# A change to a kernel

A Trainium2 kernel in raw Bass for eight cores. Each change is traced through the code before it is run; then its result is given, and at the end why.

## The inputs

The reference program's inputs, by name, type and shape, before any split over the cores:

~~~text
x: float32 [8, 256, 128]
ctx_512: float32 [8, 1601, 64]
L0_xattn_Wq: float32 [128, 128]
L0_xattn_bq: float32 [128]
L0_xattn_Wk: float32 [64, 128]
L0_xattn_bk: float32 [128]
L0_xattn_Wv: float32 [64, 128]
L0_xattn_bv: float32 [128]
L0_xattn_Wo: float32 [128, 128]
L0_xattn_bo: float32 [128]
L0_ffn_gamma1: float32 [128]
L0_ffn_Wq: float32 [128, 128]
L0_ffn_bq: float32 [128]
L0_ffn_Wdown: float32 [128, 64]
L0_ffn_bdown: float32 [64]
L0_ffn_Wup: float32 [64, 256]
L0_ffn_bup: float32 [256]
L0_ffn_Wo: float32 [128, 128]
L0_ffn_bo: float32 [128]
L0_ffn_gamma2: float32 [128]
L0_ffn_Wg: float32 [128, 8]
L0_ffn_bg: float32 [8]
L0_ffn_We: float32 [8, 128, 128]
L1_xattn_Wq: float32 [128, 1024]
L1_xattn_Wk: float32 [64, 1024]
L1_xattn_Wv: float32 [64, 1024]
L1_xattn_Wo: float32 [1024, 128]
L1_xattn_bo: float32 [128]
L1_ffn_w1: float32 [512, 128]
L1_ffn_conv_w: float32 [512, 1, 3]
L1_ffn_conv_b: float32 [512]
L1_ffn_w2: float32 [128, 512]
L2_xattn_Wq: float32 [128, 128]
L2_xattn_bq: float32 [128]
L2_xattn_Wk: float32 [64, 128]
L2_xattn_bk: float32 [128]
L2_xattn_Wv: float32 [64, 128]
L2_xattn_bv: float32 [128]
L2_ffn_macro_w: float32 [128, 4]
L2_ffn_micro_w: float32 [4, 128, 2]
L2_ffn_gate_w: float32 [8, 128, 256]
L2_ffn_up_w: float32 [8, 128, 256]
L2_ffn_down_w: float32 [8, 256, 128]
L3_xattn_Wq: float32 [128, 128]
L3_xattn_Wkv: float32 [256, 64]
L3_xattn_Wo: float32 [128, 128]
L3_ffn_gate_w: float32 [32, 128]
L3_ffn_gate_bias: float32 [32]
L3_ffn_w_gate: float32 [32, 64, 128]
L3_ffn_w_up: float32 [32, 64, 128]
L3_ffn_w_down: float32 [32, 128, 64]
L3_ffn_sh_gate: float32 [128, 128]
L3_ffn_sh_up: float32 [128, 128]
L3_ffn_sh_down: float32 [128, 128]
~~~

## The kernel

This version passes the check below. Parts that the changes do not touch are left out, as marked.

~~~python
import math
from contextlib import ExitStack
import concourse.bass as bass
from concourse import mybir
F32 = mybir.dt.float32
F16 = mybir.dt.float16
BF16 = mybir.dt.bfloat16
ALU = mybir.AluOpType
ACT = mybir.ActivationFunctionType
AX = mybir.AxisListType
P = 128
CORES = 8
B, S, D, DC, LK = 1, 256, 128, 64, 1601
NT = B * S // P
QT = S // P
# ... lines 16 to 39 left out
        first = last = None
        for k, handle in enumerate(sorted(taken, key=lambda h: h.num)):
            first = handle.num if k == 0 or handle.num != last + 1 else first
            last = handle.num
            runs[first] = last
        for first, last in runs.items():
            nc.gpsimd.sem_clear(range(first, last + 1))
        nc.all_engine_barrier()
    def sem(n):
        handle = stack.enter_context(nc.semaphore(f"{name}_{n}"))
        taken.append(handle)
        return handle
    runs = {}
    stack.callback(clear)
    return sem
class Weights:
    def __init__(self, nc, stack, name, sources, views, room):
        self.tile, self.loads, self.each, start = {}, [], {}, 0
        self.nc, self.stack, self.name, self.sources = nc, stack, name, sources
        self.arrived = stack.enter_context(nc.semaphore(f"{name}_weights"))
        for n, src in sources.items():
            shape, parts = views.get(n, (src.shape, [tuple(slice(None) for _ in src.shape)]))
            words = math.prod(shape[1:])
            tile = room[0:shape[0], start:start + words]
            self.tile[n] = tile if len(shape) == 2 else tile.rearrange("p (a b) -> p a b", a=shape[1])
            self.loads += [(self.tile[n][part], src) for part in parts]
            start += words
        self.all = 16 * len(self.loads)
    def tiles(self, *names):
        return [self.tile[n] for n in names]
    def load_each(self, sp, *names):
        for n in names:
            self.each[n] = self.stack.enter_context(self.nc.semaphore(f"{self.name}_{n}_here"))
            sp.dma_start(self.tile[n], self.sources[n]).then_inc(self.each[n], 16)
    def load_part(self, sp, n, key, part):
        self.each[key] = self.stack.enter_context(self.nc.semaphore(f"{self.name}_{key}_here"))
        sp.dma_start(self.tile[n][:, part, :], self.sources[n][:, part, :]).then_inc(self.each[key], 16)
    def load(self, sp):
        for dst, src in self.loads:
# ... lines 79 to 87 stand in the diff
        self.nc, self.g, self.stats, self.xn = nc, g, sb("stats", [P, NT, 6]), sb("xn", [P, NT, D])
        self.stats_done, self.moments_done, self.std_done = sem("stats_done"), sem("moments_done"), sem("std_done")
        self.rstd_done, self.xn_done, self.turned, self.xnT_done = sem("rstd_done"), sem("xn_done"), sem("xn_turned"), sem("xnT_done")
    def by_vector(self, dve):
        nc, g, stats = self.nc, self.g, self.stats
        for t in range(NT):
            nc.vector.bn_stats(stats[:, t, :], g.x[:, t, :]).then_inc(self.stats_done, 1)
        for t in range(NT):
            dve.wait_ge(self.stats_done, t + 1)
            nc.vector.bn_aggr(g.mv[:, t, :], stats[:, t, :]).then_inc(self.moments_done, 1)
        dve.wait_ge(self.std_done, 1)
        nc.vector.reciprocal(g.rstd[:, :], g.std[:, :]).then_inc(self.rstd_done, 1)
        dve.wait_ge(self.rstd_done, 1)
        for t in range(NT):
            nc.vector.tensor_scalar(self.xn[:, t, :], g.x[:, t, :], g.mv[:, t, 0:1], g.rstd[:, t:t + 1], ALU.subtract, ALU.mult).then_inc(self.xn_done, 1)
    def root(self, act):
        nc, g = self.nc, self.g
        act.wait_ge(self.moments_done, NT)
        nc.scalar.activation(g.std[:, :], g.mv[:, :, 1], ACT.Sqrt, bias=g.cols[:, 0:1]).then_inc(self.std_done, 1)
    def turn(self, pe, bank):
        for t in range(NT):
            pe.wait_ge(self.xn_done, t + 1)
            self.nc.tensor.transpose(bank[:, t * P:(t + 1) * P], self.xn[:, t, :], self.g.ident[:, :]).then_inc(self.turned, 1)
    def turned_out(self, act, bank):
        act.wait_ge(self.turned, NT)
        self.nc.scalar.activation(self.g.xnT[:, 0, :], bank[:, 0:S], ACT.Copy).then_inc(self.xnT_done, 1)
class ExpertSplit:
    PARTS, RAW, MOST = 4, 3, 5
    def __init__(self, nc, g, stack, sem, name, w):
        self.nc = nc
        self.raw = [stack.enter_context(nc.sbuf_tensor(f"{name}_raw_w{k}", [P, self.MOST, P], F32)) for k in range(self.RAW)]
        self.jobs = []
        for parts, n in zip([*g.experts["w16"], [g.experts["sel"]]], ("wg", "wu", "wd", "sel")):
            rows_, chunks = w[n].shape[0], w[n].shape[1]
            for k in range(self.PARTS):
                self.jobs.append((w[n], rows_, slice(k * chunks // self.PARTS, (k + 1) * chunks // self.PARTS), parts))
# ... lines 124 to 149 left out
        before = [k for k in range(job) if len(self.jobs[k][3]) == 2]
# ... lines 151 to 158 left out
def small_attention(nc, g, name, w, ahead, scale, experts, first=None):
    H, DH, HG, W = 16, 8, 4, 32
    G, HV, MROW = H // HG, DH + 1, 0
    N = HG * P
    SB, MB, PB = 2, 3, 4
# ... lines 164 to 167 left out
    WIDTHS = [(0, 512), (512, 512), (1024, 512), (1536, LK - 1536)]
    TAIL = len(WIDTHS) - 1
    with ExitStack() as c:
        sem = semaphores(nc, c, name)
        sb = lambda n, s, d=F32: c.enter_context(nc.sbuf_tensor(f"{name}_{n}", s, d))
        pb = lambda n, s: c.enter_context(nc.psum_tensor(f"{name}_{n}", s, F32))
# ... lines 174 to 187 left out
        warm = sb("warm", [P, 1])
        split = ExpertSplit(nc, g, c, sem, name, experts)
        stage = sb("stage", [DC, LK]) if first else None
        ps_s, ps_m = [pb(f"ps_s{i}", [P, 2 * N]) for i in range(SB)], [pb(f"ps_m{i}", [P, 512]) for i in range(MB)]
        ps_o = pb("ps_o", [P, P])
# ... lines 193 to 213 left out
        timed += [(head - 3, dict(kind="Q1", g=0)), (head - 2.9, dict(kind="QD", g=0))]
# ... lines 215 to 225 left out
        for u in range(G * QT):
# ... lines 227 to 229 left out
            q2 = dict(kind="Q2", **f)
# ... lines 231 to 233 left out
            for i, (j, k) in enumerate(pieces):
                timed.append((window + i * KT / len(pieces), dict(kind="M", j=j, piece=k, first=i == 0, **f)))
# ... lines 236 to 246 left out
        incs = {"S": dict(qk=1, ex=1), "PV": dict(pv=1), "M": dict(mm=1, mr=1), "MF": dict(nm=1), "K": {}, "K0": {}, "KD": {}, "KW": {}, "WS": {}, "V": {}, "QA": {},
                "Q1": dict(mj=1, mf=1), "QD": {}, "Q2": dict(mj=1, mf=1),
                "A": dict(ac=1), "TA": {}, "T": dict(mj=1, mf=1, rc=1), "W": dict(mj=1, mf=1), "O": dict(mj=1, mf=1), "B": {}, "E": {}}
        plan = Plan(timed, incs, dict(qk=0, ex=0, pv=PB, mm=0, mr=0, nm=0, mj=0, mf=1, ac=0, rc=0))
        sides = {(op["kind"], op["u"]): op for op in plan.steps if op["kind"] == "Q2"}
        turns = [op for op in plan.steps if op["kind"] in ("S", "K", "V", "QA")]
        for i, op in enumerate(turns):
            op["slot"], op["prior"] = ps_s[i % SB], turns[i - SB] if i >= SB else None
# ... lines 255 to 266 left out
        lent = [op for op in plan.steps if op["kind"] in ("M", "Q1", "Q2", "T", "W", "O")]
        for i, op in enumerate(lent):
            op["bank"], op["before"] = ps_m[i % MB], lent[i - MB] if i >= MB else None
        turn_bank = ps_m[MB - 1]
        def bank_free(engine, op):
            before = op["before"]
            if before and before["kind"] == "M":
# ... lines 274 to 298 left out
        def _(pe):
# ... lines 300 to 317 left out
            def keep_busy(times, bank=ps_m[1]):
                for k in range(times):
                    nc.tensor.matmul(bank[:, 0:P], g.ones[:, :], g.ones[:, :], start=True, stop=True)
# ... lines 321 to 326 left out
            def turn_back(op, bank, groups):
                taken = g.ident[:, :].rearrange("p (h r) -> p h r", r=W)[:, :, 0:HV]
                for gg in groups:
                    r = nc.tensor.matmul(bank[:, gg * HG * HV:(gg + 1) * HG * HV].rearrange("p (h d) -> p h d", d=HV),
                                         acc[:, gg, op["q"] * P:(op["q"] + 1) * P], taken, start=True, stop=True)
                return r
            def emit(op):
# ... lines 334 to 344 left out
                elif k == "PV":
# ... lines 346 to 353 left out
                    for i, t in enumerate(CHUNKS[op["chunk"]]):
                        n = rows(t)
                        for j in range(HG):
                            h0 = (op["g"] * HG + j) * HV
                            r = nc.tensor.matmul(ps_o[W * j:W * j + HV, 0:P], v[0:n, t, h0:h0 + HV],
                                                 prob[0:n, m % PB, i * N + j * P:i * N + (j + 1) * P], start=t == 0, stop=t == KT - 1)
                    r.then_inc(pv, 1)
                elif k == "M":
# ... lines 362 to 372 left out
                    bank, (k0, n) = op["bank"], WIDTHS[op["piece"]]
                    if op["u"] == 0 and op["piece"] == 0:
                        keep_busy(1, bank)
                    for i in range(HG if op["piece"] == TAIL else 1):
                        r = nc.tensor.matmul(bank[:, i * n:(i + 1) * n], q16[:, op["g"], op["j"] + i, op["q"] * P:(op["q"] + 1) * P],
# ... lines 378 to 400 left out
                elif k == "TA":
                    bank_free(pe, op["last"])
                    pe.wait_ge(ac, (G - 1) * QT)
                    turn_back(op, op["last"]["bank"], range(G - 1))
                elif k in ("Q1", "Q2", "T", "W", "O"):
                    bank_free(pe, op)
                    pe.wait_ge(mf, at(op, "mf", 1))
                    if k == "Q1":
# ... lines 409 to 411 left out
                        r = nc.tensor.matmul(op["bank"][:, 0:S], wq[:, op["g"], :], g.xnT[:, 0, :], start=True, stop=True)
                    elif k == "Q2":
                        pe.wait_ge(nm, at(op, "nm"))
                        for j in range(HG):
                            r = nc.tensor.matmul(op["bank"][MROW:MROW + 1, j * P:(j + 1) * P], negm[:, op["par"], j:j + 1], g.ident16[:, :], start=True, stop=True)
                    elif k == "T":
                        pe.wait_ge(ac, op["u"] + 1)
                        r = turn_back(op, op["bank"], range(G) if op["u"] < G * QT - 1 else [G - 1])
                    elif k == "W":
                        r = nc.tensor.transpose(op["bank"][:, 0:P], on[:, op["q"], :], g.ident[:, :])
                    elif k == "O":
                        weights_here(pe, "wo")
                        r = nc.tensor.matmul(op["bank"][:, 0:D], onT[:, op["q"] * P:(op["q"] + 1) * P], wo[:, :], start=True, stop=True)
# ... lines 425 to 427 left out
        def _(act):
            if first:
# ... lines 430 to 432 left out
                nc.scalar.activation(warm[:, :], g.ones[:, 0:1], ACT.Sqrt)
# ... lines 434 to 469 left out
            def emit(op):
                k = op["kind"]
                if k == "S":
# ... lines 473 to 476 left out
                    nc.scalar.activation(prob[0:n, m % PB, 0:width], op["slot"][0:n, 0:width], ACT.Exp).then_inc(ex, 1)
# ... lines 478 to 492 left out
                elif k == "Q1":
                    act.wait_ge(mj, at(op, "mj"))
                    nc.scalar.activation(qneg[:, :], op["bank"][:, 0:S], ACT.Identity, bias=bqn[:, 0:1], scale=g.cols[:, 9:10]).then_inc(qx, 1)
                    nc.scalar.activation(qf[:, 0, :], op["bank"][:, 0:S], ACT.Identity, bias=bqs[:, 0:1], scale=g.cols[:, 1:2]).then_inc(mf, 1)
                elif k == "QA":
                    nc.scalar.activation(warm[:, :], g.cols[:, 0:1], ACT.Exp)
# ... lines 499 to 502 left out
                elif k == "Q2":
                    act.wait_ge(mj, at(op, "mj"))
                    nc.scalar.activation(q16[MROW:MROW + 1, op["g"], :, op["q"] * P:(op["q"] + 1) * P],
                                         op["bank"][MROW:MROW + 1, 0:N].rearrange("p (j q) -> p j q", j=HG), ACT.Copy).then_inc(mf, 1)
                elif k == "E":
                    split.round(act, op["job"])
                elif k == "A":
                    act.wait_ge(pv, at(op, "pv"))
                    nc.scalar.activation(acc[:, op["g"], op["q"] * P:(op["q"] + 1) * P], ps_o[:, 0:P], ACT.Copy).then_inc(ac, 1)
                    if op["u"] == G * QT - 1:
                        root_ready(nc, g)
                elif k == "W":
                    act.wait_ge(mj, at(op, "mj"))
                    nc.scalar.activation(onT[:, op["q"] * P:(op["q"] + 1) * P], op["bank"][:, 0:P], ACT.Copy).then_inc(mf, 1)
            plan.run(emit)
        @block.vector
        def _(dve):
            dve.sem_inc(mf, 1)
            nc.vector.memset(ps_o[:, :], 0.0).then_inc(out_zeroed, 1)
            if first:
                nc.vector.memset(g.ones[:, :], 1.0).then_inc(ones_made, 1)
# ... lines 524 to 556 left out
            def emit(op):
                k = op["kind"]
                if k == "M":
# ... lines 560 to 562 left out
                    bank, n = op["bank"], WIDTHS[op["piece"]][1]
                    if op["piece"] == TAIL:
                        nc.vector.reduce_max(mx[:, op["par"], :, TAIL], bank[:, 0:HG * n].rearrange("p (j n) -> p j n", n=n), AX.X).then_inc(mr, 1)
                    else:
                        nc.vector.reduce_max(mx[:, op["par"], op["j"], op["piece"]:op["piece"] + 1], bank[:, 0:n], AX.X).then_inc(mr, 1)
# ... lines 568 to 573 left out
                elif k == "MF":
                    dve.wait_ge(mr, at(op, "mr"))
                    if op["u"] >= 2:
                        dve.wait_ge(mj, at(sides["Q2", op["u"] - 2], "mj"))
# ... lines 578 to 582 left out
                elif k == "T":
                    dve.wait_ge(mj, at(op, "mj"))
                    heads = op["bank"][:, 0:H * HV].rearrange("p (h r) -> p h r", r=HV)
# ... lines 586 to 589 left out
                elif k == "O":
# ... lines 591 to 593 left out
                    nc.vector.tensor_tensor(g.x[:, op["q"], :], op["bank"][:, 0:D], g.x[:, op["q"], :], ALU.add).then_inc(mf, 1)
# ... lines 595 to 640 left out
                elif k == "E":
                    split.rest(pool, op["job"])
            plan.run(emit)
def wide_attention(nc, g, name, w, ahead, H, HG, DH, scale, combined, biased):
    G = H // HG
    C1 = DC + 1
    N = HG * S
    PAIR = 2 // HG
    PB, SB, MB = 8, 3, 3
    POOLED = 9
    SV = KT - POOLED + 1
    total = B * G
    with ExitStack() as c:
        sem = semaphores(nc, c, name)
        sb = lambda n, s, d=F32: c.enter_context(nc.sbuf_tensor(f"{name}_{n}", s, d))
        pb = lambda n, s: c.enter_context(nc.psum_tensor(f"{name}_{n}", s, F32))
        wq, wk, wv, bo = w.tiles("wq", "wk", "wv", "bo")
        wo = w.tile["wo"] if combined else None
        bq = w.tile["bq"] if biased else None
        wqk = sb("wqk", [P, H, P])
        bqk = sb("bqk", [1, P]) if biased else None
        wvo = sb("wvo", [P, G, D])
        k_a, k_b, v = g.ctx_a, g.ctx_b, g.ctx_v
        q_a, q_b = sb("q_a", [P, 4, N], F16), sb("q_b", [C1, 4, N], F16)
        mx, negm = sb("mx", [P, QT, HG, NP_]), sb("negm", [P, QT, HG], F16)
        prob = sb("prob", [P, PB, N])
        sum_p, sum_v = sb("sum_p", [P, 2, N]), sb("sum_v", [P, 2, N])
        acc = sb("acc", [P, S])
        warm = sb("warm", [P, 1])
        norm = LayerNorm(nc, g, c, sem, name)
        xbo, rec2 = sb("xbo", [P, S]), sb("rec2", [P, QT])
        ps_s, ps_m = [pb(f"ps_s{i}", [P, 512]) for i in range(SB)], [pb(f"ps_m{i}", [P, 512]) for i in range(MB)]
        ps_o, ps_w = pb("ps_o", [P, 512]), pb("ps_w", [P, 512])
        qk, ex, pv, mm, mr, nm = sem("scores"), sem("exped"), sem("pv"), sem("maxmm"), sem("maxed"), sem("negmax")
        mj, mf, qc = sem("side"), sem("side_free"), sem("q_cast")
# ... lines 676 to 682 stand in the diff
            window = base - KT - LEAD
            f = dict(s=s, g=s % G, par=s % 2, par4=s % 4)
            q1, q2 = dict(kind="Q1", **f), dict(kind="Q2", **f)
            timed += [(window - 4.5, dict(kind="F", **f)), (window - 4, q1), (window - 3, dict(kind="Q1D", **f)), (base - LEAD - 0.1, dict(kind="MF", **f)), (base - LEAD + 0.2, q2)]
            pieces = [(j, q, k) for j in range(HG) for k in range(NP_) for q in range(QT)]
            for i, (j, q, k) in enumerate(pieces):
                timed.append((window + i * KT / len(pieces), dict(kind="M", j=j, q=q, piece=k, first=i == 0, queries=q1, **f)))
            for t in range(KT):
                timed.append((base + t - 3, dict(kind="S", t=t, queries=q2, **f)))
                behind = t + 1 if PAIR == 2 and t % 2 == 0 and t < KT - 1 else t
                timed.append((base + behind + 0.4 + 0.01 * (t % 2), dict(kind="PV", t=t, **f)))
            timed += [(base + KT - 0.4, dict(kind="A", **f)), (base + KT + 1.9, dict(kind="C", **f)),
                      (base + KT + 7.6, dict(kind="N", **f)), (base + KT + 8.9, dict(kind="ND", **f))]
        timed += [(KT * total + 11, dict(kind="O", **f)), (KT * total + 12, dict(kind="OD", **f))]
        assert total == 1 and G == 1
        incs = {"S": dict(qk=1, ex=1), "PV": dict(pv=1), "M": dict(mm=1, mr=1), "MF": dict(nm=1),
                "Q1": dict(mj=1, mf=1, qc=1), "Q1D": {}, "Q2": dict(mj=1, mf=1), "A": dict(ac=1),
                "N": dict(mj=1, mf=1), "ND": {}, "C": {}, "O": dict(mj=1, mf=1), "OD": {}, "F": dict(mj=1, mf=1)}
        plan = Plan(timed, incs, dict(qk=0, ex=SB, pv=PB, mm=0, mr=MB, nm=0, mj=0, mf=1, qc=0, ac=0))
        bo_mm, bo_added, ps_x = sem("bias_made"), sem("bias_added"), ps_m[MB - 1]
        ps_out = ps_s[0:QT]
        block = c.enter_context(nc.Block())
        @block.sync
        def _(sp):
            ahead.load(sp)
        @block.tensor
        def _(pe):
            pe.sem_inc(pv, PB)
# ... lines 711 to 718 stand in the diff
                        pe.wait_ge(mf, at(op["queries"], "mf"))
                    pe.wait_ge(ex, at(op, "ex", SB))
                    bank = ps_s[(op["count"]["qk"] - 1) % SB]
                    nc.tensor.matmul(bank[0:n, 0:N], k_a[:, t * P:t * P + n], q_a[:, op["par4"], :], start=True, stop=False)
                    nc.tensor.matmul(bank[0:n, 0:N], k_b[0:C1, t * P:t * P + n], q_b[:, op["par4"], :],
                                     start=False, stop=True).then_inc(qk, 1)
                elif k == "PV":
                    t, n = op["t"], rows(op["t"])
                    m = op["count"]["pv"] - PB - 1
                    if t == 0 and op["count"]["ac"] > 0:
                        pe.wait_ge(ac, at(op, "ac"))
                    pe.wait_ge(ex, at(op, "pv", PB - SB))
                    for j in range(HG):
                        r0 = DC * (t % 2 if PAIR == 2 else j)
                        r = nc.tensor.matmul(ps_o[r0:r0 + DC, 0:S], v[0:n, t, :],
                                             prob[0:n, m % PB, j * S:(j + 1) * S], start=t < PAIR, stop=t >= KT - PAIR)
                    r.then_inc(pv, 1)
                elif k == "M":
                    if op["first"]:
                        pe.wait_ge(mf, at(op["queries"], "mf"))
                    pe.wait_ge(mr, at(op, "mr", MB))
                    k0, n = PIECES[op["piece"]]
                    q0 = op["j"] * S + op["q"] * P
                    r0 = DC * (op["q"] % 2)
                    nc.tensor.matmul(ps_m[(op["count"]["mm"] - 1) % MB][:, 0:n], q_a[r0:r0 + DC, op["par4"], q0:q0 + P],
                                     g.ctx_hi[r0:r0 + DC, k0:k0 + n], start=True, stop=True).then_inc(mm, 1)
                elif k in ("F", "Q1", "Q2", "N", "O"):
                    pe.wait_ge(mf, at(op, "mf", 1))
                    if k == "F":
                        for j in range(HG):
                            h = op["g"] * HG + j
                            r = nc.tensor.matmul(ps_w[:, j * DC:(j + 1) * DC], wq[:, h, :], wk[:, h, :], start=True, stop=True)
                            if combined:
                                r = nc.tensor.matmul(ps_w[0:DC, 2 * DC + j * D:2 * DC + (j + 1) * D], wv[:, h, :], wo[:, h, :], start=True, stop=True)
                        if biased:
                            r = nc.tensor.matmul(ps_w[0:1, 2 * DC:3 * DC], bq[:, :], wk[:, 0, :], start=True, stop=True)
                    elif k == "Q1":
                        pe.wait_ge(norm.xnT_done, 1)
                        for j in range(HG):
                            if biased:
                                nc.tensor.matmul(ps_w[:, j * S:(j + 1) * S], bqk[:, :], g.ones2[0:1, :], start=True, stop=False)
                            r = nc.tensor.matmul(ps_w[:, j * S:(j + 1) * S], wqk[:, op["g"] * HG + j, :], g.xnT[:, 0, :],
                                                 start=not biased, stop=True)
                    elif k == "Q2":
                        pe.wait_ge(nm, at(op, "nm"))
                        for j in range(HG):
                            for q in range(QT):
                                c0 = j * S + q * P
                                r = nc.tensor.matmul(ps_w[DC:C1, c0:c0 + P], negm[:, q, j:j + 1], g.ident16[:, :], start=True, stop=True)
                    elif k == "N":
                        pe.wait_ge(sv, op["s"] * SV + 2 * SV)
                        for q in range(QT):
                            r = nc.tensor.matmul(ps_w[:, q:q + 1], sum_v[:, op["par"], q * P:(q + 1) * P], g.ones[:, 0:1], start=True, stop=True)
                    elif k == "O":
                        pe.wait_ge(ac, at(op, "ac"))
                        for q in range(QT):
# ... lines 775 to 781 stand in the diff
            plan.run(emit)
        @block.scalar
# ... lines 784 to 790 stand in the diff
            def emit(op):
                k = op["kind"]
                if k == "S":
                    t, n = op["t"], rows(op["t"])
                    act.wait_ge(qk, at(op, "qk"))
                    act.wait_ge(pv, at(op, "qk"))
                    st = op["s"]
                    if t >= PB:
                        act.wait_ge(sp_, st * POOLED + (POOLED + t - PB + 1))
                    elif t + KT - PB < POOLED:
                        act.wait_ge(sp_, st * POOLED + (t + KT - PB + 1))
                    else:
                        act.wait_ge(sv, st * SV + (t + KT - PB - POOLED + 1))
                    m = op["count"]["qk"] - 1
                    nc.scalar.activation(prob[0:n, m % PB, :], ps_s[m % SB][0:n, 0:N], ACT.Exp).then_inc(ex, 1)
                elif k == "F":
                    act.wait_ge(mj, at(op, "mj"))
                    if combined:
                        for j in range(HG):
                            nc.scalar.activation(wvo[j * DC:j * DC + DC, op["g"], :], ps_w[0:DC, 2 * DC + j * D:2 * DC + (j + 1) * D], ACT.Copy)
                    if biased:
                        nc.scalar.activation(bqk[:, :].rearrange("p (k c) -> p k c", k=2), ps_w[0:1, None, 2 * DC:3 * DC].broadcast_to([1, 2, DC]),
                                             ACT.Copy, scale=scale)
                    heads = slice(op["g"] * HG, (op["g"] + 1) * HG)
                    nc.scalar.activation(wqk[:, heads, :].rearrange("p h (k c) -> p h k c", k=2),
                                         ps_w[:, 0:HG * DC].rearrange("p (h c) -> p h c", h=HG)[:, :, None, :].broadcast_to([P, HG, 2, DC]),
                                         ACT.Copy, scale=scale).then_inc(mf, 1)
                    norm.turned_out(act, ps_o)
# ... lines 819 to 824 stand in the diff
                elif k == "A":
                    act.wait_ge(pv, at(op, "pv"))
                    nc.scalar.activation(acc[:, :], ps_o[:, 0:S], ACT.Copy).then_inc(ac, 1)
            plan.run(emit)
            root_ready(nc, g)
        @block.vector
        def _(dve):
            dve.sem_inc(mr, MB)
# ... lines 833 to 840 stand in the diff
                    t, n = op["t"], rows(op["t"])
                    m = op["count"]["pv"] - PB - 1
                    dve.wait_ge(ex, at(op, "pv", PB - SB))
                    dst = sum_v[0:n, op["par"], :]
                    if t == POOLED + 1:
                        nc.vector.tensor_tensor(dst, prob[:, (m - 1) % PB, :], prob[:, m % PB, :], ALU.add).then_inc(sv, 2)
                    else:
                        dve.wait_ge(sv, op["s"] * SV + (t - POOLED + SV))
                        nc.vector.tensor_tensor(dst, dst, prob[0:n, m % PB, :], ALU.add).then_inc(sv, 1)
                elif k == "C":
                    dve.wait_ge(sp_, op["s"] * POOLED + 2 * POOLED)
                    dve.wait_ge(sv, op["s"] * SV + 2 * SV - 1)
                    dst = sum_v[:, op["par"], :]
                    nc.vector.tensor_tensor(dst, dst, sum_p[:, op["par"], :], ALU.add).then_inc(sv, 1)
                elif k == "M":
                    if op["first"] and op["count"]["nm"] > 0:
                        dve.wait_ge(nm, at(op, "nm"))
                    dve.wait_ge(mm, at(op, "mm"))
                    n = PIECES[op["piece"]][1]
                    nc.vector.reduce_max(mx[:, op["q"], op["j"], op["piece"]:op["piece"] + 1],
                                         ps_m[(op["count"]["mm"] - 1) % MB][:, 0:n], AX.X).then_inc(mr, 1)
                elif k == "MF":
                    dve.wait_ge(mr, at(op, "mr"))
                    nc.vector.tensor_reduce(negm[:, :, :], mx[:, :, :, :], AX.X, ALU.max, negate=True).then_inc(nm, 1)
                elif k == "Q1D":
# ... lines 866 to 871 stand in the diff
                elif k == "OD":
                    dve.wait_ge(mj, at(op, "mj"))
                    dve.wait_ge(mf, at(op, "mf", 1))
                    for q in range(QT):
                        r = nc.vector.scalar_tensor_tensor(g.x[:, q, :], ps_out[q][:, 0:D], rec2[:, q:q + 1], xbo[:, q * D:(q + 1) * D],
                                                           ALU.mult, ALU.add)
                    r.then_inc(mf, 1)
            plan.run(emit)
        @block.gpsimd
        def _(pool):
            pool.sem_inc(sp_, POOLED)
            def emit(op):
                if op["kind"] == "PV" and 0 < op["t"] < POOLED:
                    m = op["count"]["pv"] - PB - 1
                    pool.wait_ge(ex, at(op, "pv", PB - SB))
                    dst = sum_p[:, op["par"], :]
                    if op["t"] == 1:
                        if op["s"] >= 2:
                            pool.wait_ge(sv, op["s"] * SV)
                        nc.gpsimd.tensor_tensor(dst, prob[:, (m - 1) % PB, :], prob[:, m % PB, :], ALU.add).then_inc(sp_, 2)
                    else:
                        pool.wait_ge(sp_, op["s"] * POOLED + (op["t"] + POOLED))
                        nc.gpsimd.tensor_tensor(dst, dst, prob[:, m % PB, :], ALU.add).then_inc(sp_, 1)
            plan.run(emit)
def folded_attention(nc, g, name, w, ahead, scale):
    H, HG = 16, 2
    G = H // HG
    C1 = DC + 1
    N = HG * S
    SB, MB, PB = 2, 2, 6
    CHUNKS = [list(range(2 * c, min(2 * c + 2, KT))) for c in range(-(-KT // 2))]
    NCH = len(CHUNKS)
    SUMS = NCH
    with ExitStack() as c:
        sem = semaphores(nc, c, name)
        sb = lambda n, s, d=F32: c.enter_context(nc.sbuf_tensor(f"{name}_{n}", s, d))
        pb = lambda n, s: c.enter_context(nc.psum_tensor(f"{name}_{n}", s, F32))
# ... lines 909 to 916 left out
        warm = sb("warm", [P, 1])
        ps_s, ps_m = [pb(f"ps_s{i}", [P, 2 * N]) for i in range(SB)], [pb(f"ps_m{i}", [P, 512]) for i in range(MB)]
        ps_o, ps_w = pb("ps_o", [P, 512]), pb("ps_w", [P, 512])
# ... lines 920 to 926 left out
        for s in range(G):
# ... lines 928 to 930 left out
            q1, q2 = dict(kind="Q1", **f), dict(kind="Q2", **f)
            timed += [(window - 3, q1), (window - 2.9, dict(kind="Q1D", **f)), (base - LEAD - 0.1, dict(kind="MF", **f)), (base - LEAD + 0.2, q2)]
            pieces = [(j, q, k) for j in range(HG) for k in range(NP_) for q in range(QT)]
            for i, (j, q, k) in enumerate(pieces):
                timed.append((window + i * KT / len(pieces), dict(kind="M", j=j, q=q, piece=k, first=i == 0, queries=q1, **f)))
# ... lines 936 to 940 left out
        incs = {"H": {}, "S": dict(qk=1, ex=1), "PV": dict(pv=1), "M": dict(mm=1, mr=1), "MF": dict(nm=1),
                "Q1": dict(mj=1, mf=1, qc=1), "Q1D": {}, "Q2": dict(mj=1, mf=1), "A": dict(ac=1),
                "N": dict(mj=1, mf=1), "O": dict(mj=1, mf=1, xs=QT * HG)}
        plan = Plan(timed, incs, dict(qk=0, ex=SB, pv=PB, mm=0, mr=MB, nm=0, mj=0, mf=1, qc=0, ac=0, xs=0))
# ... lines 945 to 953 left out
        def _(pe):
            pe.sem_inc(pv, PB)
            def keep_busy():
                nc.tensor.matmul(ps_s[1][:, 0:512], g.ctx_a[:, 0:P], g.ctx_a[:, 0:512], start=True, stop=True)
            for k in range(4):
                keep_busy()
            for t in range(NT):
                pe.wait_ge(xn_done, t + 1)
                nc.tensor.transpose(ps_o[:, t * P:(t + 1) * P], xn[:, t, :], g.ident[:, :]).then_inc(turned, 1)
            def emit(op):
                k = op["kind"]
                if k == "S":
# ... lines 966 to 968 left out
                    slot = ps_s[(op["count"]["qk"] - 1) % SB]
                    for i, t in enumerate(CHUNKS[op["chunk"]]):
                        n, bank = rows(t), slice(i * N, (i + 1) * N)
                        nc.tensor.matmul(slot[0:n, bank], g.ctx_a[:, t * P:t * P + n], q_a[:, op["par4"], :], start=True, stop=False)
                        r = nc.tensor.matmul(slot[0:n, bank], g.ctx_b[0:C1, t * P:t * P + n], q_b[:, op["par4"], :], start=False, stop=True)
                    r.then_inc(qk, 1)
                elif k == "PV":
# ... lines 976 to 979 left out
                    for i, t in enumerate(CHUNKS[op["chunk"]]):
                        n = rows(t)
                        for j in range(HG):
                            r = nc.tensor.matmul(ps_o[DC * j:DC * j + DC, 0:S], g.ctx_v[0:n, t, :],
                                                 prob[0:n, m % PB, i * N + j * S:i * N + (j + 1) * S], start=t == 0, stop=t == KT - 1)
                    r.then_inc(pv, 1)
                elif k == "M":
                    if op["first"]:
                        pe.wait_ge(qc, at(op["queries"], "qc"))
                    pe.wait_ge(mr, at(op, "mr", MB))
                    k0, n = PIECES[op["piece"]]
                    q0 = op["j"] * S + op["q"] * P
                    nc.tensor.matmul(ps_m[(op["count"]["mm"] - 1) % MB][:, 0:n], q_a[:, op["par4"], q0:q0 + P],
# ... lines 993 to 995 left out
                elif k in ("Q1", "Q2", "N", "O"):
                    pe.wait_ge(mf, at(op, "mf", 1))
                    if k == "Q1":
# ... lines 999 to 1003 left out
                    elif k == "Q2":
# ... lines 1005 to 1009 left out
                    elif k == "N":
                        pe.wait_ge(sp_, (op["s"] + 1) * SUMS)
                        for q in range(QT):
                            for j in range(HG):
                                c0 = j * S + q * P
                                r = nc.tensor.matmul(ps_w[:, q * HG + j:q * HG + j + 1], total[:, op["par"], c0:c0 + P], g.ones[:, 0:1], start=True, stop=True)
# ... lines 1016 to 1023 left out
        def _(act):
# ... lines 1025 to 1027 left out
            nc.scalar.activation(warm[:, :], g.ones[:, 0:1], ACT.Exp)
            act.wait_ge(turned, NT)
            nc.scalar.activation(g.xnT[:, 0, :], ps_o[:, 0:S], ACT.Copy).then_inc(xnT_done, 1)
            def emit(op):
                k = op["kind"]
                if k == "S":
# ... lines 1034 to 1040 left out
                    nc.scalar.activation(prob[0:n, m % PB, 0:width], ps_s[m % SB][0:n, 0:width], ACT.Exp).then_inc(ex, 1)
                elif k == "Q1":
                    act.wait_ge(mj, at(op, "mj"))
                    nc.scalar.activation(q_a[:, op["par4"], :], ps_w[:, 0:N], ACT.Copy).then_inc(qc, 1)
                elif k == "Q2":
                    act.wait_ge(mj, at(op, "mj"))
                    nc.scalar.activation(q_b[DC:C1, op["par4"], :], ps_w[DC:C1, 0:N], ACT.Copy).then_inc(mf, 1)
                elif k == "A":
# ... lines 1049 to 1051 left out
                    nc.scalar.activation(acc[:, op["par"], :], ps_o[:, 0:S], ACT.Copy).then_inc(ac, 1)
# ... lines 1053 to 1059 left out
        def _(dve):
            dve.sem_inc(mr, MB)
# ... lines 1062 to 1075 left out
            def emit(op):
                k = op["kind"]
                if k == "M":
# ... lines 1079 to 1082 left out
                    nc.vector.reduce_max(mx[:, op["q"], op["j"], op["piece"]:op["piece"] + 1],
                                         ps_m[(op["count"]["mm"] - 1) % MB][:, 0:n], AX.X).then_inc(mr, 1)
# ... lines 1085 to 1129 left out
def head_mix_ffn(nc, g, name, w, ahead, next_scale):
# ... lines 1131 to 1133 left out
    with ExitStack() as c:
        sem = semaphores(nc, c, name)
        sb = lambda n, s, d=F32: c.enter_context(nc.sbuf_tensor(f"{name}_{n}", s, d))
        pb = lambda n, s, d=F32: c.enter_context(nc.psum_tensor(f"{name}_{n}", s, d))
# ... lines 1138 to 1151 left out
        ps_t, ps_q, ps_u, ps_y = ([pb(f"ps_{n}{k}", [P, 512]) for k in range(2)] for n in "tquy")
        att = lambda t: ps_u[t][:, D:3 * D]
        o_raw = lambda t: ps_u[t][:, D:2 * D]
# ... lines 1155 to 1184 left out
        def _(pe):
            pe.wait_ge(w.arrived, w.all)
            nc.tensor.matmul(ps_q[0][:, 0:2 * D], wdT[:, :], wup[:, :], start=True, stop=True).then_inc(folded, 1)
            nc.tensor.matmul(ps_q[1][:, 0:C3], g.ones[0:1, :], brow[:, :], start=True, stop=False)
# ... lines 1189 to 1210 left out
            def outputs(t):
                pe.wait_ge(o_done, t + 1)
                nc.tensor.transpose(ps_u[t][:, 0:P], o[:, t, :], g.ident[:, :]).then_inc(o_turned, 1)
                nc.tensor.matmul(ps_y[t][:, 0:D], g.ones[0:1, :], bo[:, :], start=True, stop=False)
# ... lines 1215 to 1217 left out
                nc.tensor.transpose(ps_u[t][:, 0:P], z2[:, t, :], g.ident[:, :]).then_inc(z2_turned, 1)
# ... lines 1219 to 1231 left out
        def _(act):
# ... lines 1233 to 1240 left out
            def exponents(t):
                act.wait_ge(centred, t + 1)
                nc.scalar.activation(eatt[:, t, :], att(t), ACT.Exp, scale=DH ** -0.5).then_inc(exp_done, 1)
                nc.scalar.activation(e_here(t), att(t)[:, POOLED[t] * H:], ACT.Exp, scale=DH ** -0.5).then_inc(exp_done, 1)
# ... lines 1245 to 1258 left out
            def turned_out(t):
                act.wait_ge(o_turned, t + 1)
                nc.scalar.activation(oT[:, t, :], ps_u[t][:, 0:P], ACT.Copy).then_inc(oT_done, 1)
# ... lines 1262 to 1275 left out
            nc.scalar.activation(z2T[:, 0, :], ps_u[0][:, 0:P], ACT.Copy, scale=gamma2[:, 0:1]).then_inc(z2T_done, 1)
# ... lines 1277 to 1279 left out
            for t in range(NT):
                act.wait_ge(ntop_done, t + 1)
                nc.scalar.activation(eg[:, t, :], lraw[:, t, :], ACT.Exp, bias=ntop[:, t:t + 1], accum_out=gsum[:, t:t + 1]).then_inc(eg_done, 1)
# ... lines 1283 to 1300 left out
        def _(dve):
# ... lines 1302 to 1375 left out
            nc.vector.tensor_scalar(z2T[:, 1, :], ps_u[1][:, 0:P], gamma2[:, 0:1], None, ALU.mult).then_inc(z2T_done, 1)
# ... lines 1377 to 1398 left out
def conv_ffn(nc, g, name, w, ahead):
    F = 512
    FC = F // P
    HF = FC // 2
    with ExitStack() as c:
        sem = semaphores(nc, c, name)
        sb = lambda n, s, d=F32: c.enter_context(nc.sbuf_tensor(f"{name}_{n}", s, d))
        pb = lambda n, s, d=F32: c.enter_context(nc.psum_tensor(f"{name}_{n}", s, d))
        wt = w.tiles("w1", "w2")
        convw, convb = w.tiles("convw", "convb")
        stats, sized = sb("stats", [P, NT, 6]), sb("sized", [P, F])
        wa = [sb(f"wa{k}", [P, F]) for k in range(2)]
        wb = [sb(f"wb{k}", [P, F], BF16) for k in range(2)]
        wsum, wmean, wscale = sb("wsum", [P, 2]), sb("wmean", [P, 2]), sb("wscale", [P, 2])
        z, za, zi = sb("z", [P, QT, D]), sb("za", [P, QT, D]), sb("zi", [P, QT, D], BF16)
        amax, inv, scl, diag = sb("amax", [P, QT]), sb("inv", [P, QT]), sb("scl", [P, QT]), sb("diag", [P, QT, P])
        xiT, invb = sb("xiT", [P, S], BF16), sb("invb", [P, S])
        hd, y0, y1 = sb("hd", [P, FC, S + 2]), sb("y0", [P, FC, S]), sb("y1", [P, FC, S])
        y2, hs = sb("y2", [P, FC, S]), sb("hs", [P, FC, S])
        part, amax2, inv2, scl2, back2 = (sb("part", [P, 2, QT]), sb("amax2", [P, QT]), sb("inv2", [P, QT]), sb("scl2", [P, QT]),
                                          sb("back2", [P, QT]))
        ha, hi, hiT = sb("ha", [P, QT, 2, HF * P]), sb("hi", [P, QT, F], BF16), sb("hiT", [P, QT, FC, P], BF16)
        identb = sb("identb", [P, P], BF16)
        ps_b, ps_h, ps_u, ps_y = pb("ps_b", [P, 512]), pb("ps_h", [P, 1024]), pb("ps_u", [P, 1024]), pb("ps_y", [P, 512])
        ps_v = [pb(f"ps_v{q}", [P, 1024], BF16) for q in range(QT)]
        ps_t, ps_d = ps_v[0], (ps_y, ps_b)
        stats_done, moments_done, std_done, rstd_done = sem("stats_done"), sem("moments_done"), sem("std_done"), sem("rstd_done")
        sized_up, mean_mm, means_done, tern = sem("sized_up"), sem("mean_mm"), sem("means_done"), [sem(f"ternary{k}") for k in range(2)]
        identb_done, quant_step, diag_done, zi_done = sem("identb_done"), sem("quant_step"), sem("diag_done"), sem("zi_done")
        turned, xiT_done, invb_done, up, deq_done = sem("turned"), sem("xiT_done"), sem("invb_done"), sem("up"), sem("deq_done")
        convw_done = sem("convw_done")
        middle, first_tap, last_tap, shaped, back = sem("middle"), sem("first_tap"), sem("last_tap"), sem("shaped"), sem("back")
        parts, quant2_step, hi_done, turned2, hiT_done = sem("parts"), sem("quant2_step"), sem("hi_done"), sem("turned2"), sem("hiT_done")
        down, added = sem("down"), sem("added")
        block = c.enter_context(nc.Block())
        @block.sync
        def _(sp):
# ... lines 1436 to 1445 stand in the diff
                r = nc.tensor.transpose(ps_t[:, q * P:(q + 1) * P], zi[:, q, :], identb[:, :])
            r.then_inc(turned, 1)
            pe.wait_ge(diag_done, QT)
            for q in range(QT):
                r = nc.tensor.matmul(ps_b[:, q * P:(q + 1) * P], g.ones[:, :], diag[:, q, :], start=True, stop=True)
            r.then_inc(turned, 1)
            pe.wait_ge(xiT_done, 1)
            pe.wait_ge(tern[0], 3)
            for f in range(FC):
                nc.tensor.matmul(ps_h[:, f * S:(f + 1) * S], wb[0][:, f * P:(f + 1) * P], xiT[:, :], start=True, stop=True).then_inc(up, 1)
            fill_pause(nc, g, ps_u, 16)
            for f in range(FC):
                pe.wait_ge(shaped, f + 1)
                for q in range(QT):
                    c0 = f // HF * 512 + q * HF * P + f % HF * P
                    r = nc.tensor.transpose(ps_u[:, c0:c0 + P], hs[:, f, q * P:(q + 1) * P], g.ident[:, :])
                r.then_inc(back, 1)
            pe.wait_ge(invb_done, 1)
            fill_pause(nc, g, ps_b, 12)
            for q in range(QT):
                pe.wait_ge(hi_done, q + 1)
                for f in range(FC):
                    r = nc.tensor.transpose(ps_v[q][:, f * P:(f + 1) * P], hi[:, q, f * P:(f + 1) * P], identb[:, :])
                r.then_inc(turned2, 1)
            pe.wait_ge(tern[1], 3)
            for q in range(QT):
                pe.wait_ge(hiT_done, q + 1)
                for f in range(FC):
                    r = nc.tensor.matmul(ps_d[q][:, 0:D], hiT[:, q, f, :], wb[1][:, f * D:(f + 1) * D], start=f == 0, stop=f == FC - 1)
                r.then_inc(down, 1)
        @block.scalar
        def _(act):
            def magnitudes(k):
                act.wait_ge(w.arrived, w.all)
                if k == 1:
# ... lines 1481 to 1501 left out
            nc.scalar.activation(hiT[:, 0, :, :].rearrange("p f s -> p (f s)"), ps_v[0][:, 0:F], ACT.Copy).then_inc(hiT_done, 1)
            act.wait_ge(turned2, 2)
            nc.scalar.activation(hiT[:, 1, :, :].rearrange("p f s -> p (f s)"), ps_v[1][:, 0:F], ACT.Copy).then_inc(hiT_done, 1)
            root_ready(nc, g)
        @block.vector
        def _(dve):
# ... lines 1508 to 1548 left out
            nc.vector.tensor_scalar(wmean[:, :], ps_y[:, 0:2], 1.0 / (F * D), 1e-5, ALU.mult, ALU.max).then_inc(means_done, 1)
# ... lines 1550 to 1571 left out
            for k in range(2):
                dve.wait_ge(back, HF * (k + 1))
                nc.vector.tensor_reduce(part[:, k, :], ps_u[:, k * 512:(k + 1) * 512].rearrange("p (q f) -> p q f", q=QT), AX.X, ALU.max,
# ... lines 1575 to 1578 left out
            src = ps_u[:, :].rearrange("p (k q f) -> p q k f", k=2, q=QT)
# ... lines 1580 to 1592 left out
def expert_ffn(nc, g, name, w, ahead, NF, FE, shared, routing, beside):
# ... lines 1594 to 1601 left out
    with ExitStack() as c:
        sem = semaphores(nc, c, name)
        sb = lambda n, s, d=F32: c.enter_context(nc.sbuf_tensor(f"{name}_{n}", s, d))
        pb = lambda n, s, d=F32: c.enter_context(nc.psum_tensor(f"{name}_{n}", s, d))
# ... lines 1606 to 1614 left out
        warm = sb("warm", [P, 1])
        norm = LayerNorm(nc, g, c, sem, name)
        ps_g, ps_u, ps_c = ([pb(f"ps_{n}{k}", [P, 512]) for k in range(2)] for n in "guc")
        ps_o, ps_l, ps_k = pb("ps_o", [P, 512]), pb("ps_l", [P, 512]), ps_c[1]
# ... lines 1619 to 1629 left out
        def _(pe):
            pe.sem_inc(down, HB)
            def products(bank, weights, cc, parts, first, last):
                for k, (a, b) in enumerate(((0, 0), (1, 0), (0, 1))):
                    r = nc.tensor.matmul(bank, weights[a][:, cc, :], parts[b], start=first and k == 0, stop=last and k == 2)
                return r
            def gate_up(n):
# ... lines 1637 to 1639 left out
                products(ps_u[n % 2][:, 0:S], w16[1], n, z, True, True).then_inc(ins, 1)
            norm.turn(pe, ps_o)
# ... lines 1642 to 1656 left out
            for slot in range(NC + LAG):
# ... lines 1658 to 1665 left out
                if 0 <= m < NC:
                    pe.wait_ge(split, m + 3)
                    products(ps_o[:, 0:S], w16[2], m, [h1[:, m % HB, :], h2[:, m % HB, :]], m == 0, m == NC - 1).then_inc(down, 1)
            pe.wait_ge(o_out, 1)
            for q in range(QT):
                r = nc.tensor.transpose(ps_o[:, q * P:(q + 1) * P], oT[:, q * P:(q + 1) * P], g.ident[:, :])
            r.then_inc(o_turned, 1)
        @block.scalar
        def _(act):
# ... lines 1675 to 1679 left out
            nc.scalar.activation(warm[:, :], g.ones[:, 0:1], ACT.Sigmoid)
            norm.turned_out(act, ps_o)
# ... lines 1682 to 1702 left out
            nc.scalar.activation(oT[:, :], ps_o[:, 0:S], ACT.Copy, scale=1 / WS).then_inc(o_out, 1)
# ... lines 1704 to 1713 left out
        def _(dve):
# ... lines 1715 to 1718 left out
            def gated():
# ... lines 1720 to 1722 left out
                nc.vector.tensor_tensor(su[:, n, :], sg[:, n % 2, :], ps_u[n % 2][:, 0:S], ALU.mult).then_inc(su_done, 1)
# ... lines 1724 to 1745 left out
            xb = g.xb[:, 0, :]
            nc.vector.tensor_tensor(xb, ps_o[:, 0:S], xb, ALU.add).then_inc(added, 1)
# ... lines 1748 to 1826 left out
def network(nc, a, out):
    with ExitStack() as c:
# ... lines 1829 to 1831 left out
        g.xb = g.x[:, :, :].rearrange("p (b q) d -> p b (q d)", q=QT)
# ... lines 1833 to 1835 left out
        g.ident, g.ones = sb("ident", [P, P]), sb("ones", [P, P])
# ... lines 1837 to 1879 left out
def laid_out(inputs):
# ... lines 1881 to 1959 left out
    a["f3.before"] = np.broadcast_to(np.tril(np.ones((8, 8), np.float32), -1), (P, 8, 8))
# ... lines 1961 to 1969 left out
        for core in range(CORES):
# ... lines 1971 to 1980 left out
~~~

## The check

Each version is built for the chip and then run in the instruction-level simulator with its race detector on. The run must end, and the outputs must be finite and agree with the reference within bounds. A version can fail by a data race, a semaphore race, a deadlock, NaN or inf, wrong values, a read of memory that it has not written, or a refusal by the build. The simulator fills memory that was never written with NaN and refuses most reads of bytes that still belong to an earlier tile.

## Change 1, to the kernel above

~~~diff
--- before.py
+++ after.py
@@ -79,9 +79,9 @@
             sp.dma_start(dst, src).then_inc(self.arrived, 16)
 def root_ready(nc, g):
     nc.scalar.activation(g.root[:, :], g.cols[:, 0:1], ACT.Sqrt)
-def fill_pause(nc, g, bank, n):
+def fill_pause(nc, g, bank, n, columns=P):
     for _ in range(n):
-        nc.tensor.matmul(bank[:, 0:P], g.ones[:, :], g.ones[:, :], start=True, stop=True)
+        nc.tensor.matmul(bank[:, 0:columns], g.ones[:, :], g.ones[:, 0:columns], start=True, stop=True)
 class LayerNorm:
     def __init__(self, nc, g, stack, sem, name):
         sb = lambda n, s: stack.enter_context(nc.sbuf_tensor(f"{name}_{n}", s, F32))
@@ -676,7 +676,6 @@
         ac = sem("acc_out")
         sp_, sv = sem("sum_pool"), sem("sum_vector")
         LEAD = 8
-        PAUSE = {"F": 4, "Q1": 4, "Q2": 3}
         timed = []
         for s in range(total):
             base = KT * s
@@ -711,8 +710,10 @@
             pe.wait_ge(w.arrived, w.all)
             def emit(op):
                 k = op["kind"]
-                if k in PAUSE or k == "M":
-                    fill_pause(nc, g, ps_s[0], PAUSE.get(k, 4 if op.get("first") else 1))
+                if k == "M":
+                    fill_pause(nc, g, ps_s[0], 4 if op["first"] else 1, P // 2)
+                elif k == "Q2":
+                    fill_pause(nc, g, ps_s[0], 3)
                 if k == "S":
                     t, n = op["t"], rows(op["t"])
                     if t == 0:
@@ -775,7 +776,9 @@
                             r = nc.tensor.matmul(ps_out[q][:, 0:D], acc[:, q * P:(q + 1) * P], wvo[:, 0, :], start=True, stop=True)
                     r.then_inc(mj, 1)
                     if k == "F":
+                        fill_pause(nc, g, ps_s[0], 2)
                         norm.turn(pe, ps_o)
+                    elif k == "Q1":
                         for q in range(QT):
                             r = nc.tensor.matmul(ps_x[:, q * D:(q + 1) * D], g.ones[0:1, :], bo[:, :], start=True, stop=True)
                         r.then_inc(bo_mm, 1)
@@ -784,7 +787,6 @@
         def _(act):
             act.sem_inc(ex, SB)
             norm.root(act)
-            nc.scalar.activation(warm[:, :], g.ones[:, 0:1], ACT.Exp)
             if not combined:
                 act.wait_ge(w.arrived, w.all)
                 nc.scalar.activation(wvo[:, 0, :], wv[:, 0, :], ACT.Copy)
@@ -819,6 +821,7 @@
                 elif k == "Q1":
                     act.wait_ge(mj, at(op, "mj"))
                     nc.scalar.activation(q_a[:, op["par4"], :], ps_w[:, 0:N], ACT.Copy).then_inc(qc, 1)
+                    nc.scalar.activation(warm[:, :], g.ones[:, 0:1], ACT.Exp)
                 elif k == "Q2":
                     act.wait_ge(mj, at(op, "mj"))
                     nc.scalar.activation(q_b[DC:C1, op["par4"], :], ps_w[DC:C1, 0:N], ACT.Copy).then_inc(mf, 1)
@@ -833,8 +836,6 @@
             dve.sem_inc(mf, 1)
             dve.sem_inc(sv, SV)
             norm.by_vector(dve)
-            dve.wait_ge(bo_mm, 1)
-            nc.vector.tensor_tensor(xbo[:, :], ps_x[:, 0:S], g.xb[:, 0, :], ALU.add).then_inc(bo_added, 1)
             def emit(op):
                 k = op["kind"]
                 if k == "PV" and op["t"] > POOLED:
@@ -866,6 +867,8 @@
                     dve.wait_ge(qc, at(op, "qc"))
                     nc.vector.scalar_tensor_tensor(q_b[0:DC, op["par4"], :], q_a[0:DC, op["par4"], :], g.cols[0:DC, 5:6],
                                                    ps_w[0:DC, 0:N], ALU.mult, ALU.add).then_inc(mf, 1)
+                    dve.wait_ge(bo_mm, 1)
+                    nc.vector.tensor_tensor(xbo[:, :], ps_x[:, 0:S], g.xb[:, 0, :], ALU.add).then_inc(bo_added, 1)
                 elif k == "ND":
                     dve.wait_ge(mj, at(op, "mj"))
                     nc.vector.reciprocal(rec2[:, :], ps_w[:, 0:QT]).then_inc(mf, 1)
@@ -1436,10 +1439,10 @@
             ahead.load(sp)
         @block.tensor
         def _(pe):
-            fill_pause(nc, g, ps_u, 8)
+            fill_pause(nc, g, ps_u, 3)
             pe.wait_ge(sized_up, 2)
             nc.tensor.matmul(ps_y[:, 0:2], g.ones[:, :], wsum[:, :], start=True, stop=True).then_inc(mean_mm, 1)
-            fill_pause(nc, g, ps_u, 10)
+            fill_pause(nc, g, ps_u, 2)
             pe.wait_ge(identb_done, 1)
             pe.wait_ge(zi_done, 1)
             for q in range(QT):
~~~

### Trace

1. The diff, in order.
 - `fill_pause` gains `columns=P`. It narrows the moving operand to `g.ones[:, 0:columns]` and the output to `bank[:, 0:columns]`.
 - wide_attention drops the `PAUSE` table.
 - PE `emit`: fills now run only before M (4 or 1, of `P // 2` columns) and before Q2 (3), in `ps_s[0]`.
 - PE tail: F gets 2 fills before `norm.turn`. The `bo` products into `ps_x`, with `bo_mm`, move from F to Q1.
 - ACT: the Exp into `warm` moves from after `norm.root` to after Q1's copy.
 - DVE: the wait on `bo_mm` and the add into `xbo` (`bo_added`) leave the preamble and land in Q1D, after its `mf` increment.
 - conv_ffn: the fills in `ps_u` go from 8 to 3 and from 10 to 2.

2. Fill operands. With `columns` = 64 the matmul has stationary [128,128], moving [128,64] and output [128,64] fp32, or 256 bytes per partition. That sits inside one 2 KiB bank. `start=True` on a closed group leaves no partial sum behind. Other callers keep the default P. Legal.

3. Fill target. Could `ps_s[0]` hold scores or outputs when a fill lands? `assert total == 1 and G == 1` leaves one head group. M ops lie from `window` = base-21 (if KT = 13, from LK = 1601) up to about base-8. Q2 is at base-7.8 and the first S at base-3. O uses `ps_out = ps_s[0:QT]` much later. F's two fills are earlier still. All these writers of `ps_s[0]` are on PE, and the Trainium skill's TensorE page says matmuls start and complete in program order. No reader exists before the first S, so this closes. `op["first"]` exists on every M op, since the builder passes `first=i == 0`.

4. ACT's moved Exp. It writes `warm`, which no printed line of wide_attention reads, and reads `g.ones[:, 0:1]`, as before. `qc` is incremented by the copy before it, so the Exp only delays ACT's later work. It adds no wait, so no cycle arises.

5. Could the moved `bo_mm` wait deadlock? PE order is F (products, `mj`, fills, `norm.turn`), then Q1 (waits `norm.xnT_done`, products, `mj`, then the bo products and `bo_mm`). DVE order is `by_vector`, then Q1D (`qc`, the `scalar_tensor_tensor` with `mf`, the wait on `bo_mm`, the add). `by_vector` needs `std_done` from ACT, which needs only `moments_done`. `norm.turn` needs `xn_done` from DVE. `bo_mm` follows Q1's products on PE with no printed wait between. Every wait has a supplier ahead of it, so there is no hang here.

6. Do the bo products read filled memory? `bo` comes through `w.tiles`, and `pe.wait_ge(w.arrived, w.all)` stands at the head of PE's block. `g.ones[0:1, :]` was used by the same lines before. Output columns are q*128..q*128+127 for QT = 2, 256 columns in all, exactly what `ps_x[:, 0:S]` reads. Both products share one bank with `start=True`, but nothing accumulates across them. Values are complete once `bo_mm` fires.

7. Who uses that bank next? `ps_x = ps_m[MB - 1]` and MB = 3, so it is `ps_m[2]`. M writes `ps_m[(op["count"]["mm"] - 1) % MB]`. The first M has count 1 and takes `ps_m[0]`, the second `ps_m[1]`, the third (count 3) `ps_m[2]`. Three pieces certainly exist: 1601 keys at no more than 512 per bank make at least four widths, times QT = 2.
 Question: does anything make the third M wait for DVE's add to finish reading `ps_m[2]`?

8. Waits in front of the third M. `pe.wait_ge(mr, at(op, "mr", MB))`: the plan starts `mr` at 3 and DVE does `dve.sem_inc(mr, MB)`. The inclusive count for M number 3 is 6, less the lag of 3 gives `mr` >= 3, which the initial increment already meets. `at` is in left-out lines. That reading is the one that fits the ring: M number 4, the first reuse of `ps_m[0]`, then needs `mr` >= 4, exactly one reduce. So `mr` does not cover the first use of `ps_m[2]`.

9. The other wait is at the first M: `pe.wait_ge(mf, at(op["queries"], "mf"))`, with `queries=q1`. Q1's `mf` increment is DVE's `scalar_tensor_tensor` in Q1D, `.then_inc(mf, 1)`. Before the change the add into `xbo` stood in DVE's preamble, ahead of that instruction. The Trainium skill's PSUM page calls the VectorE queue strict FIFO, so `mf` came behind the add. After the change the lines read: increment `mf`, then `dve.wait_ge(bo_mm, 1)`, then `tensor_tensor(xbo, ps_x[:, 0:S], ...)`. The value that releases PE now precedes the read.

10. Does `bo_added` close it? The add increments it, but no PE line in wide_attention waits on it; its only printed uses are creation and that increment. DVE's M waits `mm` and follows the add in queue order, but that orders DVE's reduces, not PE's write. `bo_mm` orders PE's products before the add, the opposite direction.

11. A concrete interleaving. Q1D's first instruction completes and `mf` rises. PE runs M 1 into `ps_m[0]`, a narrow fill, M 2 into `ps_m[1]`, a fill, and M 3 into `ps_m[2][:, 0:n]`. DVE meanwhile starts the add reading `ps_m[2][:, 0:256]`. The two touch the same bytes with no semaphore between them. The fills give only distance in time. The same page makes a TensorE write beside a VectorE read of one bank a collision, and late reads could also take score values for the bias.

12. Remaining places. `xbo` is read in OD, much later on DVE behind waits on `mj`. `g.xb` is not rewritten until OD. In conv_ffn, removing fills removes no wait: `sized_up`, `identb_done` and `zi_done` stay, and `ps_u` is later written by transposes on the same PE queue. These hold.

13. Weighing. Builds, operands and waits are otherwise sound and nothing hangs. The one fault is the third M's write to `ps_m[2]` against DVE's read of `ps_x`. It is unordered on every schedule because the release moved ahead of the read. The race detector should report this first, before any value is compared.

Verdict before the run: it fails with a data race (chance of passing: 5 in 100).

### Result

The version failed with a data race.

~~~text
PsumBankConflict: PSUM bank conflict (core 0): PE WRITE(a2_ps_m2) and the earlier DVE READ(a2_ps_m2) both use PSUM bank 5, partitions 0-31, and nothing orders them: the earlier instruction is DVE instruction #456 and engine PE is only synchronized with DVE instructions through #455.
Prior Instruction I-4653 : DVE TensorTensor wait:S[a2_bias_made]>=1 out=[dt.float32@a2_xbo_set:[[256, 128], [1, 256]]] in=[dt.float32@a2_ps_m2_set:[[512, 128], [1, 256]], dt.float32@x_sb_set:[[256, 128], [1, 256]]] op=AluOpType.add  update:S[a2_bias_added]++1
Current Instruction I-4465 :  PE Matmult wait:S[a2_maxed]>=3 out=[dt.float32@a2_ps_m2_set:[[512, 128], [1, 400]]] in=[dt.float16@ctx_hi_set+401:[[1601, 64], [1, 400]], dt.float16@a2_q_a_set:[[1024, 64], [1, 128]]] start_tensor_calc=True stop_tensor_calc=True tile_size=(64, 128) tile_position=(0, 0)  update:S[a2_maxmm]++1
~~~

## Trying a fix

Steps 8 to 10 found it. DVE #456 is Q1D's add into `a2_xbo`; #455, the last that PE is ordered behind, is the `mf` release. The Matmult waiting `a2_maxed` >= 3 is the third M, in `ps_m[2]`; it must wait for `bo_added`.

~~~diff
--- before.py
+++ after.py
@@ -742,4 +742,6 @@
                     q0 = op["j"] * S + op["q"] * P
                     r0 = DC * (op["q"] % 2)
+                    if op["count"]["mm"] == MB:
+                        pe.wait_ge(bo_added, 1)
                     nc.tensor.matmul(ps_m[(op["count"]["mm"] - 1) % MB][:, 0:n], q_a[r0:r0 + DC, op["par4"], q0:q0 + P],
                                      g.ctx_hi[r0:r0 + DC, k0:k0 + n], start=True, stop=True).then_inc(mm, 1)
~~~

Count MB is the first M into `ps_m[2]`, so its write now follows the add's read, and later users follow on the PE queue. The add needs only `bo_mm`, which PE supplies in Q1, and Q1D stands before every M in the plan, so no cycle arises. `bo_added` is raised once, to 1. The moved Exp and the fewer fills remove no wait; a fault behind this one in left-out lines is the remaining risk. Chance of passing: 93 in 100.

The patched version passed the check.

The pass confirms that a PE wait on `bo_added` before the third M closes the conflict and lets the kernel finish, though the patched version was not run on a chip. It cures the fault at the first write to `ps_m[2]` and keeps the change; PE gives up only the overlap of that M with the add. Another place to mend is Q1D, with the wait on `bo_mm` and the add put before the `scalar_tensor_tensor`.

## Why change 1 failed

An increment on a DVE instruction covers none of the work queued after it on DVE, so at least one increment that PE waits for before it writes the borrowed bank must come with or after the last read of that bank. Before the change the add in the preamble stood ahead of the `mf` increment, and that protected the read.

A run on a chip could go wrong: the Trainium skill's PSUM page says a TensorE write and a VectorE read of one bank and quadrant at once raise `PSUM_COLLISION`, and the read mostly returns wrong data. Whether the two would overlap in time on a chip was not tested.

The trace in hindsight. The forecast before the run was right. Step 9 decided it: the `mf` that releases PE now comes before the add's read of `ps_x`. Step 8 rested on `at`, whose lines are left out; the message's `wait:S[a2_maxed]>=3` confirms its value. The moving offset of 401 and length of 400 fit the third M, likely piece 1 of the first query tile, since `PIECES` is left out.

Step 10 decided the rest: nothing on PE waited on `bo_added`. The patched version supplies that wait and passes.

To carry over. When a read of a borrowed PSUM bank is moved on its engine's queue, check that the bank's next writer still waits, directly or through other engines, for an increment on that read, on a later compute instruction or drain of its engine, or behind a wait that covers the read, including the first trip round a ring whose waits start satisfied.
